# A change to a kernel

A Trainium2 kernel in raw Bass. Each change is traced through the code before it is run; then its result is given, and at the end why.

## The inputs

From the reference program:

~~~python
kernel_name = 'mk_xattn_seq_d1_seqx_r4_088bf2'
_drawn_inputs = setup_inputs
def setup_inputs(seed: int=0):
    np.random.seed(seed)
    _w = jnp.asarray
    def _rec_inputs():
        import jax
        import jax.numpy as jnp
        _rk = jax.random.key(seed)
        x = -0.000719 + 1.001 * jax.random.normal(jax.random.fold_in(_rk, 1), (8, 112, 320), jnp.float32)
        _lenS = 112 - jax.random.randint(jax.random.fold_in(_rk, 7), (8,), 0, max(1, 112 // 4) + 1, jnp.int32)
        _lenS2 = 375 - jax.random.randint(jax.random.fold_in(_rk, 8), (8,), 0, max(1, 375 // 4) + 1, jnp.int32)
        _ctx_2048P = jax.random.normal(jax.random.fold_in(_rk, 11), (8, 16, 512), jnp.float32)
        _ctx_2048c = jax.random.dirichlet(jax.random.fold_in(_rk, 511), 0.3 * jnp.ones((16,), jnp.float32), (8, 375))
        _ctx_2048t = jnp.einsum('bsk,bkd->bsd', _ctx_2048c, _ctx_2048P)
        _ctx_2048t = _ctx_2048t * jax.lax.rsqrt(jnp.mean(jnp.square(_ctx_2048t)) + 1e-12) * 0.953939
        ctx_2048 = 0.00257118 + 0.99863 * (_ctx_2048t + 0.3 * jax.random.normal(jax.random.fold_in(_rk, 611), (8, 375, 512), jnp.float32))
        fside_S_0 = jax.random.uniform(jax.random.fold_in(_rk, 12), (112,), jnp.float32, 0.0, 0.999706)
        return (x, ctx_2048, fside_S_0)
    x, ctx_2048, fside_S_0 = _rec_inputs()
    def _L0_xattn_setup():
        import jax, jax.numpy as jnp
        import numpy as np
        HEADS = 20
        NUM_TOKENS = 4
        IP_SCALE = 1.0
        SEM_SCALE = 0.5
        RESCALE = 1.0
        EPS = 1e-12
        def _l2norm(x, axis=-1):
            n = jnp.sqrt(jnp.sum(x * x, axis=axis, keepdims=True))
            return x / jnp.maximum(n, EPS)
        key = jax.random.key(seed)
        ks = jax.random.split(key, 10)
        B, S, C = (2, 256, 320)
        T, E = (81, 512)
        inp = {'hidden_states': jax.random.normal(ks[0], (B, S, C), jnp.float32), 'encoder_hidden_states': jax.random.normal(ks[1], (B, T, E), jnp.float32), 'spatial_mask': jax.random.uniform(ks[2], (S,), jnp.float32), 'W_q': jax.random.normal(ks[3], (C, C), jnp.float32) * C ** (-0.5), 'W_k': jax.random.normal(ks[4], (E, C), jnp.float32) * E ** (-0.5), 'W_v': jax.random.normal(ks[5], (E, C), jnp.float32) * E ** (-0.5), 'W_k_ip': jax.random.normal(ks[6], (E, C), jnp.float32) * E ** (-0.5), 'W_v_ip': jax.random.normal(ks[7], (E, C), jnp.float32) * E ** (-0.5), 'W_out': jax.random.normal(ks[8], (C, C), jnp.float32) * C ** (-0.5), 'b_out': jnp.zeros((C,), jnp.float32)}
        return inp
    _L0_xattn_all = _L0_xattn_setup()
    _L0_xattn_in = {k: v for k, v in _L0_xattn_all.items() if k in ('W_q', 'W_k', 'W_v', 'W_k_ip', 'W_v_ip', 'W_out', 'b_out')}
    del _L0_xattn_all
    return {'x': x, 'ctx_2048': ctx_2048, 'fside_S_0': fside_S_0, 'L0_xattn_W_q': _L0_xattn_in['W_q'], 'L0_xattn_W_k': _L0_xattn_in['W_k'], 'L0_xattn_W_v': _L0_xattn_in['W_v'], 'L0_xattn_W_k_ip': _L0_xattn_in['W_k_ip'], 'L0_xattn_W_v_ip': _L0_xattn_in['W_v_ip'], 'L0_xattn_W_out': _L0_xattn_in['W_out'], 'L0_xattn_b_out': _L0_xattn_in['b_out']}
def setup_inputs(seed=0):
    import zlib
    import numpy as np
    out = dict(_drawn_inputs(seed))
    spreads = {'L0_xattn_b_out': (0.0, 0.1)}
    factors = {}
    for name, (base, spread) in spreads.items():
        noise = np.random.default_rng([zlib.crc32(name.encode()), seed]).standard_normal(out[name].shape)
        drawn = base * np.exp(spread * noise) if base else spread * noise
        out[name] = jnp.asarray(drawn.astype(out[name].dtype))
    for name, factor in factors.items():
        out[name] = (out[name] * factor).astype(out[name].dtype)
    return out
~~~

## The kernel

This version passes the check below. Parts that the changes do not touch are left out, as marked.

~~~python
import numpy as np
import concourse.bass as bass
from concourse import mybir
from contextlib import ExitStack
B, S, C, E = 8, 112, 320, 512
NTOK, NIP = 375, 4
T = NTOK - NIP
H, D = 20, 16
NG = 5
TP = 384
KW = T + 1
KH = KW // 2
KT = 2 * TP
IP0 = KW
EPS = 1e-12
NP = NTOK + 1
MV = 22
ROWS = (128, 128, T - 256)
CW = (128, 128, 64)
GOFF = (0, 384, 640)
STACK = ((0, 3), (1, 2), (2, 1))
FILLS = 17
FIRST, REST = 2, 6
HH = 10
K0 = (len(STACK) + 6) * 16
WARM = 15
KQ = (len(STACK) + 6) * 16
def kq(b):
    return KQ * (b // 3) + (16 * len(STACK) if b % 3 == 0 else KQ + 16)
def spread(core, *others):
    keyed = []
    for w, units in enumerate((core,) + others):
        keyed += [((k + 0.5) / len(units), w, u) for k, u in enumerate(units)]
    return [u for _, _, u in sorted(keyed, key=lambda t: (t[0], t[1]))]
def flat(units):
    return [v for u in units for v in (u if isinstance(u, list) else [u])]
ROUNDS = ("S0 K0 m g m K1 S1 m v S2 m G0 m",
          "S0 m g m K2 m S1 v m S2 G1 m",
          "S0 m T0 T1 g m r0 G2 m S1 m pw v S2 m V0",
          "Kr S0 r1 m g m V1 m S1 m m v r2 S2 mT z V2",
          "p E g pT v cT S0 S1 o S2")
EARLY = ("K0 S0 m g m S1 K1 S2 m m m",
         "S0 m g m S1 K2 m S2 v m m",
         "S0 m g m S1 m v S2 V0 m m",
         "Kr S0 m g m V1 m S1 m m v S2 mT V2",
         "E g2 g1 S0 g0 S1 v S2")
LATE = "p S0 g2 g1 pT g0 S1 v cT S2 o"
LAST = ("S0 g2 S1 g1 g0 S2 v T0 T1",
        "S0 r0 pw g2 S1 g1 g0 S2 v",
        "S0 r1 g2 S1 g1 r2 g0 S2 v",
        "S0 z g2 S1 g1 p g0 S2 v pT T0'",
        "g2 cT r0' pw' g1 o g0 r1' v vW r2' z' p'")
def master_schedule():
    def split(b):
        return [("E", b, 0), ("El", b, 0), ("E", b, 1), ("El", b, 1)]
    qs = [[("q", c, n) for c in range(3)] for n in range(2)]
    order = [("w", 0)] + split(0) + qs[0]
    order += [("K", 0, c) for c in range(3)] + [("Kr", 0), ("w", 1)] + qs[1] + [("kip", c) for c in range(3)] + [("vip",)] + split(1)
    order += [("G", 0, i) for i in range(3)] + [("K", 1, c) for c in range(3)] + [("Kr", 1)]
    side = [("V", 0, 0), ("V", 0, 1), ("V", 0, 2)] + [("qip", b) for b in range(B)]
    side = spread(side, [("max", 0, h) for h in range(H)])
    cut = side.index(("qip", 3))
    order += side[:cut] + split(2) + side[cut:]
    order += [("mT", 0), ("G", 1, 0), ("G", 1, 1), ("St", 0, 0), ("G", 1, 2), ("St", 0, 1), ("St", 0, 2)]
    for b in range(B):
        n, f = b + 1, b - 1
        maxes = iter([("max", n, h) for h in range(H)])
        for r, words in enumerate(LAST if n == B else ROUNDS if b else EARLY):
            g = NG * b + r
            unit = {"S0": ("St", g + 1, 0), "S1": ("St", g + 1, 1), "S2": ("St", g + 1, 2)} if g + 1 < NG * B else {}
            if g:
                unit.update({"v": ("pv", g - 1)})
            if n < B:
                unit.update({"V0": ("V", n, 0), "V1": ("V", n, 1), "V2": ("V", n, 2), "mT": ("mT", n)})
            if b and n < B:
                unit.update({"G0": ("G", n, 0), "G1": ("G", n, 1), "G2": ("G", n, 2)})
            if n + 1 < B:
                unit.update({"K0": ("K", n + 1, 0), "K1": ("K", n + 1, 1), "K2": ("K", n + 1, 2), "Kr": ("Kr", n + 1)})
            if b:
                unit.update({"T0": ("T", f, 0), "T1": ("T", f, 1), "pw": ("pw", f, 0), "r0": ("r", f, 0, 0), "r1": ("r", f, 0, 1),
                             "r2": ("r", f, 0, 2), "z": ("z", f, 0), "p": ("p", f, 0), "pT": ("pT", f), "cT": ("cT", f),
                             "o": ("o", f)})
            if n == B:
                unit.update({"vW": ("vW", b)})
                unit.update({"T0'": ("T", b, 0), "pw'": ("pw", b, 0), "r0'": ("r", b, 0, 0), "r1'": ("r", b, 0, 1),
                             "r2'": ("r", b, 0, 2), "z'": ("z", b, 0), "p'": ("p", b, 0)})
            if b in (B - 3, B - 2) and r == NG - 1:
                words = LATE
            for w in words.split():
                if w == "g":
                    order += [("gram", g, j) for j in (2, 1, 0)]
                elif w in ("g2", "g1", "g0"):
                    order.append(("gram", g, int(w[1])))
                elif w == "m":
                    order += [u for u in [next(maxes, None)] if u and n < B]
                elif w == "E":
                    order += split(b + 3) if b + 3 < B else []
                elif w in unit:
                    order.append(unit[w])
    b = B - 1
    order += [("pv", NG * B - 1), ("T", b, 1), ("vWo", b), ("end", 0), ("pw", b, 1), ("cT", b), ("ot", b), ("end", 1), ("z", b, 1), ("end", 2)]
    order += [("pT", b), ("o", b)]
    return order
def behind(order):
    out, held = [], []
    for u in order:
        if u[0] in ("K", "G") and u[1] >= 2:
            out, held = out + held, [u]
        else:
            out.append(u)
            if u[0] in ("max", "gram", "mT", "o"):
                out, held = out + held, []
    return out + held
RING = ("K", "G", "V", "T", "pT", "cT", "o", "max", "mT")
NR = 3
PRO = ("q", "kip", "vip", "qip")
def heads(b, i):
    return slice(0, H) if b < B - 1 else (slice(0, 12), slice(12, H))[i]
def build(nc, xT, xr, ctxT, ctxip, mask, wq, wk, wv, wkip, wvip, wout, bout, ident_d, hm_q, hm_v, krow, out):
    f32, bf16 = mybir.dt.float32, mybir.dt.bfloat16
    ALU = mybir.AluOpType
    ACT = mybir.ActivationFunctionType
    AX = mybir.AxisListType
    order = master_schedule()
    seq = {u: n for n, u in enumerate([u for u in order if u[0] in RING])}
    posp = {u: n for n, u in enumerate([u for u in order if u[0] in PRO])}
    kd = nc.dram_tensor("kd", [2, 3, C, TP], bf16, kind="Internal").ap()
    qd = nc.dram_tensor("qd", [2, 3, 4, C, S], bf16, kind="Internal").ap()
    vd = nc.dram_tensor("vd", [B, NIP, C], f32, kind="Internal").ap()
    ctx = ExitStack()
    with ctx:
        def sb(name, shape, dt=f32):
            return ctx.enter_context(nc.sbuf_tensor(name, shape, dt))
        def sem(name):
            return ctx.enter_context(nc.semaphore(name))
# ... lines 136 to 155 left out
        ET_IP = sb("ET_IP", [128, 4, B * NIP])
# ... lines 157 to 163 left out
        ident = sb("ident", [128, 128])
# ... lines 165 to 171 left out
        OT = [sb(f"OT{i}", [128, NG, S]) for i in range(2)]
        R = sb("R", [S, H, 32])
# ... lines 174 to 181 left out
        tn = sb("tn", [S, H, D])
        pTs = sb("pTs", [H * NIP, S])
        cTs = sb("cTs", [128, 3, S])
# ... lines 185 to 193 left out
        vr = [vx[0:H * NIP, C * i:C * i + C] for i in range(2)]
# ... lines 195 to 203 left out
        P = [ctx.enter_context(nc.psum_tensor(f"P{i}", [128, 512], f32)) for i in range(2)]
        Y = [ctx.enter_context(nc.psum_tensor(f"Y{i}", [128, 512], f32)) for i in range(2)]
        O = ctx.enter_context(nc.psum_tensor("O", [128, 512], f32))
        PR = [ctx.enter_context(nc.psum_tensor(f"PR{i}", [128, 512], f32)) for i in range(NR)]
# ... lines 208 to 236 left out
        s_xr = [sem(f"s_xr{i}") for i in range(2)]
        s_ring = sem("s_ring")
        s_free = [sem(f"s_free{i}") for i in range(NR)]
        s_kh = sem("s_kh")
        s_kres = sem("s_kres")
# ... lines 242 to 244 left out
        s_ms = sem("s_ms")
        s_mr = [sem(f"s_mr{i}") for i in range(2)]
        s_st = sem("s_st")
        s_exp = sem("s_exp")
        s_er = sem("s_er")
        s_gram = sem("s_gram")
        s_P = sem("s_P")
        s_S = sem("s_S")
        s_o = sem("s_o")
        s_pv = sem("s_pv")
        s_ot = sem("s_ot")
        s_R = sem("s_R")
        s_sd = sem("s_sd")
        s_clamp = sem("s_clamp")
        s_rd = sem("s_rd")
        s_tn = sem("s_tn")
        s_nip = sem("s_nip")
        s_zs = sem("s_zs")
        s_zx = sem("s_zx")
        s_z = sem("s_z")
        s_ze = sem("s_ze")
        s_zr = sem("s_zr")
        s_pl = sem("s_pl")
        s_p = sem("s_p")
        s_pTs = sem("s_pTs")
        s_cTs = sem("s_cTs")
        s_vp = sem("s_vp")
        s_va = sem("s_va")
        s_xb = sem("s_xb")
        s_fin = sem("s_fin")
        s_out = [sem(f"s_out{i}") for i in range(2)]
        s_d = sem("s_d")
        s_a = sem("s_a")
        def transposed(b, n):
            cut = 3 if b == B - 1 else 4
            return (0, cut) if n == 0 else (cut, NG)
        def filled(eng, u):
            eng.wait_ge(s_ring, seq[u] + 1)
        def freed(eng, n):
            eng.wait_ge(s_free[n % NR], n // NR + 1)
        block = ctx.enter_context(nc.Block())
        def written(b):
            return 64 * b
        def q_written(eng, halves=2):
            for n in range(halves):
                eng.wait_ge(s_qw[n], 16 * 3)
        @block.sync
        def _(sp):
            def load_q(b):
                o = 0
                arrived = s_kr[b % 3] if b else s_k0
                for i, n in STACK:
                    for _ in range(n):
                        sp.dma_start(qst[b % 3][o:o + D, :, :].rearrange("d h s -> d (h s)"),
                                     qd[b // 4, i, b % 4].rearrange("(d h) s -> d (h s)", d=D)).then_inc(arrived, 16)
                        o += D
            def load_k(b):
                o = 0
                for i, n in STACK:
                    sp.dma_start(kst[b % 3][o:o + D * n, :, :].rearrange("d h t -> d (h t)"),
                                 kd[b % 2, 0:n].rearrange("j (d h) t -> (j d) (h t)", d=D)).then_inc(s_kr[b % 3], 16)
                    o += D * n
            def load_k_first():
                for hs, arrived in ((slice(0, HH), s_k0), (slice(HH, H), s_kr[0])):
                    o = 0
                    for i, n in STACK:
                        sp.dma_start(kst[0][o:o + D * n, hs, :],
                                     kd[0, 0:n].rearrange("j (d h) t -> (j d) h t", d=D)[:, hs, :]).then_inc(arrived, 16)
                        o += D * n
            def load_e(b):
                if b < B:
                    filled(sp, ("K", b - 1, 2))
                    sp.dma_start(et[:, :, :], ctxT[b]).then_inc(s_et, 16)
            def load_x(n):
                for c in range(3):
                    sp.dma_start(xT_s[0:CW[c], c, 448 * n:448 * n + 448],
                                 xT[128 * c:128 * c + CW[c], 448 * n:448 * n + 448]).then_inc(s_x[n], 16)
            load_x(0)
            sp.dma_start(wk_s, wk.rearrange("(c p) n -> p c n", p=128)).then_inc(s_wk, 16)
            sp.dma_start(et[:, :, :], ctxT[0]).then_inc(s_et, 16)
            load_x(1)
            ip = [(ET_IP[:, :, :], ctxip), (hq[:, :, :], hm_q), (wkip_s, wkip.rearrange("(c p) n -> p c n", p=128)),
                  (wvip_s, wvip.rearrange("(c p) n -> p c n", p=128))]
            first = [(kst[0][96:99, :, :], krow.rearrange("r (h t) -> r h t", h=H)), (ident[:, :], ident_d)]
            rest = [(hv[:, :], hm_v), (mask_s[:, :], mask), (bias[:, :], bout.partition_broadcast(S))]
            rest += [(wo_s[0:CW[c], c, :], wout[128 * c:128 * c + CW[c], :]) for c in range(3)]
            assert len(first) == FIRST and len(rest) == REST
            for u in order:
                if u[0] == "q":
                    c, n, w = u[1], u[2], CW[u[1]]
# ... lines 335 to 357 left out
                elif u[0] == "K" and u[2] == 2:
# ... lines 359 to 361 left out
                    if b >= 2:
                        sp.wait_ge(s_kr[(b - 2) % 3], kq(b - 2))
                        if b == 2:
                            sp.wait_ge(s_k0, K0)
                    for c in range(2):
                        sp.dma_start(kd[b % 2, :, 128 * c:128 * c + 128, :].rearrange("j p t -> p j t"),
# ... lines 368 to 371 left out
                if u[0] == "Kr":
# ... lines 373 to 377 left out
                    if b >= 3:
                        sp.wait_ge(s_st, 3 * NG * (b - 2))
                        filled(sp, ("max", b - 3, H - 1))
                    if b == 1:
# ... lines 382 to 397 left out
                if u[0] == "St" and u[1] % NG == 1 and u[2] == 0 and u[1] // NG < B - 2:
                    b = u[1] // NG + 2
                    if b > 2:
                        sp.wait_ge(s_st, 3 * NG * (b - 2))
                        filled(sp, ("max", b - 3, H - 1))
                    load_q(b)
                if u[0] == "St" and u[1] % NG == 0 and u[2] == 0:
# ... lines 405 to 407 left out
                    if b >= 2:
                        filled(sp, ("cT", b - 2))
                    sp.dma_start(vr[b % 2], vd[b].unsqueeze(0).broadcast_to([H, NIP, C])).then_inc(s_vr[b % 2], 16)
                    if b >= 2:
                        sp.wait_ge(s_fin, b - 1)
# ... lines 413 to 423 left out
        def _(pool):
            fills = [0]
            def fill(region, value):
                pool.memset(region, value).then_inc(s_set, 1)
                fills[0] += 1
                pool.wait_ge(s_set, fills[0])
# ... lines 430 to 450 left out
            def link(ins):
                chain[0] += 1
                ins.then_inc(s_pl, 1)
                pool.wait_ge(s_pl, chain[0])
            for u in order:
# ... lines 456 to 472 left out
                if u[0] == "gram" and u[2] < 2 and u[1] < NG * B - 1:
                    g, j = u[1], u[2]
                    total = pa[g % 2]
                    pool.wait_ge(s_P, 3 * g + 3 - j)
                    if j == 0:
                        pool.wait_ge(s_S, 2 * g + 1)
# ... lines 479 to 485 left out
                if u[0] == "T":
# ... lines 487 to 489 left out
                    if i == 0:
                        pool.wait_ge(s_vr[b % 2], 16 * (b // 2 + 1))
                        pool.tensor_tensor(vr[b % 2], vr[b % 2], hv[:, :], ALU.mult).then_inc(s_vb, 1)
                    if (b, i) != (B - 1, 1) and (i == 1 or b == B - 1):
                        hs = heads(b, i)
# ... lines 495 to 505 left out
                if u[0] in ("r", "p"):
# ... lines 507 to 515 left out
                    elif u[3] == 0:
# ... lines 517 to 519 left out
                        pool.tensor_tensor(tn[:, hs, :], R[:, hs, 0:D], rden[:, hs].unsqueeze(2).broadcast_to([S, w, D]),
                                           ALU.mult).then_inc(s_tn, 1)
                    elif u[3] == 1:
                        if b == 0:
# ... lines 524 to 541 left out
        def _(act):
            for c in range(3):
                act.dma_start(wq_s[0:CW[c], c, :], wq[128 * c:128 * c + CW[c], :]).then_inc(s_x[0], 16)
            act.dma_start(wv_s, wv.rearrange("(c p) n -> p c n", p=128)).then_inc(s_wr_, 16)
            for u in order:
                k = u[0]
                bank = PR[seq[u] % NR] if k in RING else None
                if u == ("w", 0):
                    act.wait_ge(s_wk, 16)
                    act.activation(wk2[:, :, :], wk_s[:, :, 256:C], ACT.Copy)
                    act.activation(wkh[:, :, :], wk_s[:, :, 0:256], ACT.Copy).then_inc(s_wh, 1)
                elif u == ("w", 1):
                    act.wait_ge(s_wr_, 16)
                    act.activation(wvh[:, :, :], wv_s, ACT.Copy).then_inc(s_wh, 1)
                elif k == "E":
                    b, sl = u[1], slice(2 * u[2], 2 * u[2] + 2)
                    act.wait_ge(s_et, 16 * (b + 1))
                    if b >= 2:
                        filled(act, ("V", b - 2, 2))
                    act.activation(eh[b % 2][:, sl, :], et[:, sl, :], ACT.Copy).then_inc(s_eh, 1)
                elif k in PRO:
                    act.wait_ge(s_pp, posp[u] + 1)
# ... lines 564 to 568 left out
                    elif k == "kip":
                        act.activation(kipT[0:CW[u[1]], u[1], :], src[0:CW[u[1]], 0:32], ACT.Copy).then_inc(s_pa, 1)
                    elif k == "vip":
                        act.activation(vip, src[0:32, 0:C], ACT.Copy).then_inc(s_pa, 1)
                    else:
                        act.activation(Sip[:, u[1], :], src[0:S, 0:80], ACT.Copy).then_inc(s_pa, 1)
                elif k == "K":
                    b, c, w = u[1], u[2], (KW, KW, KH)[u[2]]
                    filled(act, u)
                    if b:
                        act.wait_ge(s_kw, written(b))
                    act.activation(ks[:, 0, TP * c:TP * c + w], bank[:, 0:w], ACT.Copy).then_inc(s_kh, 1)
                elif k == "G":
                    b, i, r = u[1], u[2], ROWS[u[2]]
                    filled(act, u)
                    if b == 0:
                        act.wait_ge(s_set, FILLS)
                    if b >= 2:
                        act.wait_ge(s_gram, 3 * NG * (b - 1))
                    a = min(128, T - 128 * i)
                    act.activation(Gh[b % 2][0:r, GOFF[i]:GOFF[i] + a], bank[0:r, 0:a], ACT.Copy)
                    rest = T - 128 * i - a
                    if rest:
                        act.activation(Gh[b % 2][0:r, GOFF[i] + a:GOFF[i] + a + rest], bank[0:r, a:a + rest],
                                              ACT.Copy, scale=2.0)
                    if b >= 2:
                        act.wait_ge(s_pv, NG * (b - 1))
                    act.activation(Vt[b % 2][0:r, i, :, 16:20],
                                   bank[0:r, IP0 - 128 * i:NP - 128 * i].unsqueeze(1).broadcast_to([r, H, NIP]),
                                   ACT.Copy).then_inc(s_gh, 1)
                elif k == "V":
                    b, i, r = u[1], u[2], ROWS[u[2]]
                    filled(act, u)
                    if b >= 2:
                        act.wait_ge(s_pv, NG * (b - 1))
                    act.activation(Vt[b % 2][0:r, i, :, 0:D], bank[0:r, 0:C].rearrange("p (h d) -> p h d", d=D),
                                   ACT.Copy).then_inc(s_free[seq[u] % NR], 1)
                elif k == "St":
                    g, c = u[1], u[2]
                    act.wait_ge(s_st, 3 * g + c + 1)
# ... lines 609 to 613 left out
                    if g >= 2:
                        act.wait_ge(s_gram, 3 * (g - 1))
                    act.activation(er[g % 2][:, 448 * c:448 * c + 448], e, ACT.Copy).then_inc(s_er, 1)
                elif k == "pv":
                    g = u[1]
                    b, r = divmod(g, NG)
                    act.wait_ge(s_pv, g + 1)
                    if b >= 2:
                        filled(act, ("T", b - 2, 1))
                    sl = (g % 4) * S
                    act.activation(OT[b % 2][:, r, :], O[:, sl:sl + S], ACT.Copy).then_inc(s_ot, 1)
                elif k == "T":
                    b, n = u[1], u[2]
                    filled(act, u)
                    if b:
                        act.wait_ge(s_p, b)
                    lo, hi = transposed(b, n)
                    act.activation(R[:, 4 * lo:4 * hi, :], bank[0:S, 0:128 * (hi - lo)].rearrange("p (h d) -> p h d", d=32),
                                   ACT.Copy).then_inc(s_free[seq[u] % NR], 1)
                elif k == "z":
                    hs = heads(u[1], u[2])
                    act.wait_ge(s_z, u[1] + u[2] + 1)
                    act.activation(pe_[:, hs, :], z[:, hs, :], ACT.Exp).then_inc(s_ze, 1)
                elif k == "vW":
                    act.wait_ge(s_vp, 1)
                    filled(act, ("K", u[1], 2))
                    act.wait_ge(s_el, 2 * B)
                    for c, w in enumerate(CW):
                        last = act.activation(vrT[0:w, c, :], P[1][0:w, 80 * c:80 * c + 80], ACT.Copy)
                    last.then_inc(s_va, 1)
                elif k == "ot":
                    act.wait_ge(s_vp, 2)
                    act.activation(vrWo, P[0][0:80, 0:C], ACT.Copy).then_inc(s_va, 1)
                elif k == "pT":
                    filled(act, u)
                    act.activation(pTs[:, :], bank[0:80, 0:S], ACT.Copy).then_inc(s_free[seq[u] % NR], 1)
                elif k == "cT":
                    filled(act, u)
                    act.activation(cTs[:, 0:2, :], bank[:, 0:2 * S].rearrange("p (c s) -> p c s", c=2), ACT.Copy)
                    act.activation(cTs[0:64, 2, :], bank[0:64, 2 * S:3 * S], ACT.Copy).then_inc(s_free[seq[u] % NR], 1)
        @block.vector
        def _(dve):
            chain = [0]
            def link(ins):
                chain[0] += 1
                ins.then_inc(s_d, 1)
                dve.wait_ge(s_d, chain[0])
            dve.memset(O[:, :], 0.0).then_inc(s_o, 1)
            for u in behind(order):
                k = u[0]
                bank = PR[seq[u] % NR] if k in RING else None
                if k == "El" and u[1] < 2:
                    b, sl = u[1], slice(2 * u[2], 2 * u[2] + 2)
                    dve.wait_ge(s_eh, 2 * b + u[2] + 1)
                    dve.tensor_tensor(el[b % 2][:, sl, :], et[:, sl, :], eh[b % 2][:, sl, :].bitcast(f32),
                                      ALU.subtract).then_inc(s_el, 1)
                if u == ("w", 0):
                    dve.wait_ge(s_wh, 1)
                    dve.tensor_tensor(wkl[:, :, :], wk_s[:, :, 0:256], wkh[:, :, :].bitcast(f32), ALU.subtract).then_inc(s_wl, 1)
                if u == ("w", 1):
                    dve.wait_ge(s_wh, 2)
                    dve.tensor_tensor(wvl[:, :, :], wv_s, wvh[:, :, :].bitcast(f32), ALU.subtract).then_inc(s_wl, 1)
                if k == "q":
                    c, n, w = u[1], u[2], CW[u[1]]
                    i = posp[u]
                    dve.wait_ge(s_pa, i + 1)
# ... lines 680 to 686 left out
                elif u == ("V", 0, 0):
                    dve.wait_ge(s_wi, 16 * 4)
                    dve.tensor_tensor(sq[:, :, :], ET_IP[:, :, :], ET_IP[:, :, :], ALU.mult).then_inc(s_sq, 1)
                    for c, w in enumerate(CW):
                        dve.wait_ge(s_pa, posp[("kip", c)] + 1)
                        src = kipT[0:w, c, :].rearrange("p (b n) -> p b n", b=B).unsqueeze(2).broadcast_to([w, B, H, NIP])
# ... lines 693 to 695 left out
                elif k == "K":
                    b, c, w = u[1], u[2], (KW, KW, KH)[u[2]]
                    dve.wait_ge(s_kh, 3 * b + c + 1)
                    if c == 0 and b >= 2:
                        dve.wait_ge(s_ksp, b - 1)
                    dve.tensor_tensor(kr[:, TP * c:TP * c + w], bank[:, 0:w], ks[:, 0, TP * c:TP * c + w],
                                      ALU.subtract).then_inc(s_kres, 1)
                    dve.wait_ge(s_kres, 3 * b + c + 1)
                    dve.sem_inc(s_free[seq[u] % NR], 1)
                    if b == 0:
                        if c == 0:
# ... lines 707 to 710 left out
                elif k == "G":
# ... lines 712 to 720 left out
                    if rest:
                        low = dve.scalar_tensor_tensor(gl[0:r, o + a:o + a + rest], bank[0:r, a:a + rest], 2.0,
                                                       gh[0:r, o + a:o + a + rest].bitcast(f32), ALU.mult, ALU.subtract)
                    low.then_inc(s_free[seq[u] % NR], 1)
                elif k == "max":
                    b, h = u[1], u[2]
                    filled(dve, u)
                    dve.tensor_reduce(mx[b % 2][:, h:h + 1], bank[0:S, 0:T], AX.X, ALU.max).then_inc(s_free[seq[u] % NR], 1)
                elif k == "mT":
                    b = u[1]
# ... lines 731 to 734 left out
                    link(dve.tensor_scalar(ma[:, 0, :], p, -1.0, None, ALU.mult))
                    dve.scalar_tensor_tensor(mr[:, :], p, -1.0, ma[:, 0, :], ALU.mult, ALU.subtract).then_inc(s_free[seq[u] % NR], 1)
                    freed(dve, seq[u])
                    link(dve.tensor_copy(ma[:, 1, :], mr[:, :]))
                    dve.tensor_tensor(ma[:, 2, :], mr[:, :], ma[:, 1, :], ALU.subtract).then_inc(s_ms, 1)
                elif k == "gram":
# ... lines 741 to 749 left out
                    dve.tensor_tensor((pz, pm, pa[g % 2])[j], eb[g % 3][:, 448 * j:448 * j + 448], Y[y % 2][:, 0:448],
                                      ALU.mult).then_inc(s_P, 1)
                elif k == "T" and u == ("T", 0, 1):
                    dve.wait_ge(s_nq, 3)
# ... lines 754 to 758 left out
                elif k == "end":
# ... lines 760 to 762 left out
                    if u[1] == 0:
# ... lines 764 to 767 left out
                        dve.tensor_tensor(tn[:, hs, :], R[:, hs, 0:D], rden[:, hs].unsqueeze(2).broadcast_to([S, w, D]),
                                          ALU.mult).then_inc(s_tn, 1)
                        link(dve.tensor_tensor(zz, R[:, hs, 16:20],
                                               nip[:, NIP * b:NIP * b + NIP].unsqueeze(1).broadcast_to([S, w, NIP]), ALU.mult))
# ... lines 772 to 788 left out
                elif k in ("r", "p"):
# ... lines 790 to 796 left out
                    elif u[3] == 0:
# ... lines 798 to 801 left out
                        if b:
                            dve.wait_ge(s_tn, b)
                        dve.reciprocal(rden[:, hs], R[:, hs, 20]).then_inc(s_rd, 1)
                    elif u[3] == 2:
# ... lines 806 to 809 left out
                elif k == "o":
# ... lines 811 to 813 left out
                    rr = res[b % 2][:, :]
                    dve.tensor_tensor(rr, bank[0:S, 0:C], rr, ALU.add).then_inc(s_free[seq[u] % NR], 1)
                    freed(dve, seq[u])
                    dve.sem_inc(s_fin, 1)
# ... lines 818 to 822 left out
        def _(pe):
            def mm(o, st, mv, start, stop, **kw):
                return pe.matmul(o, st, mv, start=start, stop=stop, **kw)
            pe.wait_ge(s_set, 1)
            for _ in range(WARM):
                mm(Y[1][:, 0:448], Gh[0][:, 0:128], Gh[0][:, 0:448], True, True)
            for u in order:
# ... lines 830 to 869 left out
                elif k == "K":
# ... lines 871 to 881 left out
                    else:
                        for i in range(4):
                            for n in range(2):
                                last = mm(bank[64 * n:64 * n + 64, 0:KH], wk2[:, i, :], et[:, i, KH * n:KH * n + KH], i == 0, i == 3)
                    last.then_inc(s_ring, 1)
                elif k == "G":
                    b, j, r = u[1], u[2], ROWS[u[2]]
                    d = bank[0:r, 0:NP - 128 * j]
                    for i in range(4):
# ... lines 891 to 894 left out
                        last = mm(d, tl[:, sl], th[:, ml], False, i == 3)
                    last.then_inc(s_ring, 1)
                elif k == "V":
                    b, j, r = u[1], u[2], ROWS[u[2]]
# ... lines 899 to 901 left out
                    for i in range(4):
                        mm(bank[0:r, 0:C], eh[b % 2][:, i, sl], wvh[:, i, :], i == 0, False)
                        mm(bank[0:r, 0:C], eh[b % 2][:, i, sl], wvl[:, i, :], False, False)
                        last = mm(bank[0:r, 0:C], el[b % 2][:, i, sl], wvh[:, i, :], False, i == 3)
                    last.then_inc(s_ring, 1)
                elif k == "max":
                    b, h = u[1], u[2]
                    if b == 0 and h == 0:
                        pe.wait_ge(s_k0, K0)
                    if h == (0 if b else HH):
                        pe.wait_ge(s_kr[b % 3], kq(b))
                    mm(bank[0:S, 0:T], qst[b % 3][0:96, h, :], kst[b % 3][0:96, h, 0:T], True, True).then_inc(s_ring, 1)
                elif k == "mT":
                    b = u[1]
                    if b == 0:
                        pe.wait_ge(s_w, 16 * FIRST)
                    freed(pe, seq[("max", b, H - 1)])
                    pe.transpose(bank[0:H, 0:S], mx[b % 2][:, :], ident[0:S, 0:S]).then_inc(s_ring, 1)
                elif k == "St":
                    g, c = u[1], u[2]
# ... lines 922 to 926 left out
                    if n >= 2:
                        pe.wait_ge(s_exp, n - 1)
                    if r == 0 and c == 0:
                        pe.wait_ge(s_mr[b % 2], 48 * (b // 2 + 1))
                    for j in range(4):
                        h = 4 * r + j
                        last = mm(P[n % 2][:, S * j:S * j + S], kst[b % 3][0:99, h, 128 * c:128 * c + 128],
                                  qst[b % 3][:, h, :], True, True)
                    last.then_inc(s_st, 1)
                elif k == "gram":
                    g, j = u[1], u[2]
                    b, r = divmod(g, NG)
                    y = 3 * g + 2 - j
                    if y >= 2:
                        pe.wait_ge(s_P, y - 1)
                    if j == 2 and r == 0:
                        freed(pe, seq[("G", b, 2)])
                    if j == 2:
                        pe.wait_ge(s_er, 3 * g + 3)
                    d = Y[y % 2][:, 0:448]
                    for i in range(j + 1):
                        o = GOFF[i] + 128 * (j - i)
                        mv = er[g % 2][:, 448 * i:448 * i + 448]
                        mm(d, Gh[b % 2][:, o:o + 128], mv, i == 0, False)
                        last = mm(d, Gl[b % 2][:, o:o + 128], mv, False, i == j)
                    last.then_inc(s_gram, 1)
                elif k == "pv":
                    g = u[1]
                    b, r = divmod(g, NG)
                    if g == 0:
                        pe.wait_ge(s_nq, 3)
                    if r == 0:
                        freed(pe, seq[("V", b, 2)])
                    if g:
                        pe.wait_ge(s_ot, g)
                    sl = (g % 4) * S
                    for c in range(3):
                        for j in range(4):
                            mm(O[32 * j:32 * j + MV, sl:sl + S], Vt[b % 2][:, c, 4 * r + j, :],
                               eb[g % 3][:, 448 * c + S * j:448 * c + S * j + S], c == 0, False)
                    parts = [pa[g % 2]] if g < NG * B - 1 else [pa[g % 2], pm, pz]
                    for n, part in enumerate(parts):
                        if g < NG * B - 1:
                            pe.wait_ge(s_S, 2 * g + 2)
                        else:
                            pe.wait_ge(s_P, 3 * g + n + 1)
                        for j in range(4):
                            last = mm(O[32 * j:32 * j + MV, sl:sl + S], usel[:, :],
                                      part[:, S * j:S * j + S], False, n + 1 == len(parts))
                    last.then_inc(s_pv, 1)
                elif k == "T":
                    b, n = u[1], u[2]
                    lo, hi = transposed(b, n)
                    pe.wait_ge(s_ot, NG * b + hi)
                    for r in range(lo, hi):
                        last = pe.transpose(bank[0:S, 128 * (r - lo):128 * (r - lo) + 128], OT[b % 2][:, r, :], ident[:, :])
                    last.then_inc(s_ring, 1)
                elif k == "pT":
                    b = u[1]
                    pe.wait_ge(s_p, b + (2 if b == B - 1 else 1))
                    pe.transpose(bank[0:80, 0:S], pe_[:, :, :].rearrange("p h n -> p (h n)"), ident[0:S, 0:S]).then_inc(s_ring, 1)
                elif k == "cT":
                    b = u[1]
                    pe.wait_ge(s_vb, b + 1)
                    pe.wait_ge(s_tn, b + (2 if b == B - 1 else 1))
                    if b < B - 1:
                        freed(pe, seq[("pT", b)])
                    t = tn[:, :, :].rearrange("p h d -> p (h d)")
                    for c in range(3):
                        o = bank[0:CW[c], S * c:S * c + S]
                        last = mm(o, t[:, 128 * c:128 * c + CW[c]], ident[0:S, 0:S], True, b == B - 1)
                        if b < B - 1:
                            last = mm(o, vr[b % 2][:, 128 * c:128 * c + CW[c]], pTs[:, :], False, True)
                    last.then_inc(s_ring, 1)
                elif k == "vW":
                    b = u[1]
                    pe.wait_ge(s_vb, b + 1)
                    pe.wait_ge(s_exp, 3 * NG * B)
                    for c in range(3):
                        last = pe.transpose(P[1][0:CW[c], 80 * c:80 * c + 80], vr[b % 2][:, 128 * c:128 * c + CW[c]], ident[0:80, 0:80])
                    last.then_inc(s_vp, 1)
                elif k == "vWo":
                    b = u[1]
                    pe.wait_ge(s_va, 1)
                    for c in range(3):
                        last = mm(P[0][0:80, 0:C], vrT[0:CW[c], c, :], wo_s[0:CW[c], c, :], c == 0, c == 2)
                    last.then_inc(s_vp, 1)
                elif k == "ot":
                    b = u[1]
                    n = seq[("o", b)]
                    freed(pe, n - NR)
                    freed(pe, seq[("cT", b)])
                    for c in range(3):
                        mm(PR[n % NR][0:S, 0:C], cTs[0:CW[c], c, :], wo_s[0:CW[c], c, :], c == 0, False)
                elif k == "o" and u[1] == B - 1:
                    b = u[1]
                    pe.wait_ge(s_va, 2)
                    freed(pe, seq[("pT", b)])
                    mm(bank[0:S, 0:C], pTs[:, :], vrWo, False, True).then_inc(s_ring, 1)
                elif k == "o":
                    b = u[1]
                    if b == 0:
                        pe.wait_ge(s_w2, 16 * REST)
                    freed(pe, seq[("cT", b)])
                    for c in range(3):
                        last = mm(bank[0:S, 0:C], cTs[0:CW[c], c, :], wo_s[0:CW[c], c, :], c == 0, c == 2)
                    last.then_inc(s_ring, 1)
def kernel(x, ctx_2048, fside_S_0, L0_xattn_W_q, L0_xattn_W_k, L0_xattn_W_v, L0_xattn_W_k_ip, L0_xattn_W_v_ip,
           L0_xattn_W_out, L0_xattn_b_out):
    import ml_dtypes
    import concourse.bacc as bacc
    from concourse.bass_utils import run_bass_kernel_spmd
    x = np.asarray(x)
    ctxv = np.asarray(ctx_2048)
    c = np.arange(3 * 128)
    by_d = np.arange(C).reshape(H, D).T.reshape(C)
    hm_q = ((c.reshape(3, 128).T[:, :, None] % H == np.arange(H)) & (c.reshape(3, 128).T[:, :, None] < C)).astype(np.float32)
    hm_v = (np.arange(H * NIP)[:, None] // NIP == np.arange(C)[None, :] // D).astype(np.float32)
    ctxT = np.zeros((B, 128, 4, NP), np.float32)
    cols = ctxv.transpose(0, 2, 1).reshape(B, 4, 128, NTOK).transpose(0, 2, 1, 3)
# ... lines 1047 to 1067 left out
    }
    nc = bacc.Bacc("TRN2", target_bir_lowering=False, num_devices=1)
    args = {n: nc.dram_tensor(n, a.shape, mybir.dt.from_np(a.dtype), kind="ExternalInput").ap() for n, a in arrays.items()}
    out = nc.dram_tensor("out", (B, S, C), mybir.dt.float32, kind="ExternalOutput").ap()
# ... lines 1072 to 1075 left out
~~~

## The check

Each version is built for the chip and then run in the instruction-level simulator with its race detector on. The run must end, and the outputs must be finite and agree with the reference within bounds. A version can fail by a data race, a semaphore race, a deadlock, NaN or inf, wrong values, a read of memory that it has not written, or a refusal by the build. The simulator fills memory that was never written with NaN and refuses most reads of bytes that still belong to an earlier tile.

## Change 1, to the kernel above

~~~diff
--- before.py
+++ after.py
@@ -36,19 +36,19 @@
     return [v for u in units for v in (u if isinstance(u, list) else [u])]
 ROUNDS = ("S0 K0 m g m K1 S1 m v S2 m G0 m",
           "S0 m g m K2 m S1 v m S2 G1 m",
-          "S0 m T0 T1 g m r0 G2 m S1 m pw v S2 m V0",
+          "S0 m g2 T0 T1 g1 g0 m r0 G2 m S1 m pw v S2 m V0",
           "Kr S0 r1 m g m V1 m S1 m m v r2 S2 mT z V2",
           "p E g pT v cT S0 S1 o S2")
-EARLY = ("K0 S0 m g m S1 K1 S2 m m m",
+EARLY = ("m S0 m K1 g m S1 m S2 m",
          "S0 m g m S1 K2 m S2 v m m",
          "S0 m g m S1 m v S2 V0 m m",
          "Kr S0 m g m V1 m S1 m m v S2 mT V2",
-         "E g2 g1 S0 g0 S1 v S2")
-LATE = "p S0 g2 g1 pT g0 S1 v cT S2 o"
+         "E g v S0 S1 S2")
+LATE = "p g pT v S0 cT S1 S2 o"
 LAST = ("S0 g2 S1 g1 g0 S2 v T0 T1",
         "S0 r0 pw g2 S1 g1 g0 S2 v",
         "S0 r1 g2 S1 g1 r2 g0 S2 v",
-        "S0 z g2 S1 g1 p g0 S2 v pT T0'",
+        "S0 z g2 p S1 g1 g0 S2 v pT T0'",
         "g2 cT r0' pw' g1 o g0 r1' v vW r2' z' p'")
 def master_schedule():
     def split(b):
@@ -61,7 +61,7 @@
     side = spread(side, [("max", 0, h) for h in range(H)])
     cut = side.index(("qip", 3))
     order += side[:cut] + split(2) + side[cut:]
-    order += [("mT", 0), ("G", 1, 0), ("G", 1, 1), ("St", 0, 0), ("G", 1, 2), ("St", 0, 1), ("St", 0, 2)]
+    order += [("mT", 0)] + [("G", 1, i) for i in range(3)] + [("St", 0, 0), ("St", 0, 1), ("K", 2, 0), ("St", 0, 2)]
     for b in range(B):
         n, f = b + 1, b - 1
         maxes = iter([("max", n, h) for h in range(H)])
@@ -98,7 +98,8 @@
                 elif w in unit:
                     order.append(unit[w])
     b = B - 1
-    order += [("pv", NG * B - 1), ("T", b, 1), ("vWo", b), ("end", 0), ("pw", b, 1), ("cT", b), ("ot", b), ("end", 1), ("z", b, 1), ("end", 2)]
+    order += [("pv", NG * B - 1), ("T", b, 1), ("cT0", b), ("vWo", b, 0), ("end", 0), ("pw", b, 1)]
+    order += [("cT", b), ("ot", b, 0), ("vWo", b, 1), ("ot", b, 1), ("end", 1), ("z", b, 1), ("end", 2)]
     order += [("pT", b), ("o", b)]
     return order
 def behind(order):
@@ -269,6 +270,8 @@
         s_pTs = sem("s_pTs")
         s_cTs = sem("s_cTs")
         s_vp = sem("s_vp")
+        s_cp = sem("s_cp")
+        s_ca = sem("s_ca")
         s_va = sem("s_va")
         s_xb = sem("s_xb")
         s_fin = sem("s_fin")
@@ -641,12 +644,19 @@
                     for c, w in enumerate(CW):
                         last = act.activation(vrT[0:w, c, :], P[1][0:w, 80 * c:80 * c + 80], ACT.Copy)
                     last.then_inc(s_va, 1)
-                elif k == "ot":
+                elif k == "vWo" and u[2] == 1:
                     act.wait_ge(s_vp, 2)
                     act.activation(vrWo, P[0][0:80, 0:C], ACT.Copy).then_inc(s_va, 1)
                 elif k == "pT":
                     filled(act, u)
                     act.activation(pTs[:, :], bank[0:80, 0:S], ACT.Copy).then_inc(s_free[seq[u] % NR], 1)
+                elif k == "cT0":
+                    act.wait_ge(s_cp, 1)
+                    act.activation(cTs[:, 0, :], Y[0][:, 0:S], ACT.Copy).then_inc(s_ca, 1)
+                elif k == "cT" and u[1] == B - 1:
+                    filled(act, u)
+                    act.activation(cTs[:, 1, :], bank[:, S:2 * S], ACT.Copy)
+                    act.activation(cTs[0:64, 2, :], bank[0:64, 2 * S:3 * S], ACT.Copy).then_inc(s_free[seq[u] % NR], 1)
                 elif k == "cT":
                     filled(act, u)
                     act.activation(cTs[:, 0:2, :], bank[:, 0:2 * S].rearrange("p (c s) -> p c s", c=2), ACT.Copy)
@@ -985,18 +995,29 @@
                     b = u[1]
                     pe.wait_ge(s_p, b + (2 if b == B - 1 else 1))
                     pe.transpose(bank[0:80, 0:S], pe_[:, :, :].rearrange("p h n -> p (h n)"), ident[0:S, 0:S]).then_inc(s_ring, 1)
+                elif k == "cT0":
+                    b = u[1]
+                    pe.wait_ge(s_P, 3 * NG * B)
+                    pe.wait_ge(s_tn, b + 1)
+                    t = tn[:, :, :].rearrange("p h d -> p (h d)")
+                    pe.transpose(Y[0][:, 0:S], t[:, 0:128], ident[0:S, 0:S]).then_inc(s_cp, 1)
+                elif k == "cT" and u[1] == B - 1:
+                    b = u[1]
+                    pe.wait_ge(s_tn, b + 2)
+                    t = tn[:, :, :].rearrange("p h d -> p (h d)")
+                    for c in (1, 2):
+                        last = pe.transpose(bank[0:CW[c], S * c:S * c + S], t[:, 128 * c:128 * c + CW[c]], ident[0:S, 0:S])
+                    last.then_inc(s_ring, 1)
                 elif k == "cT":
                     b = u[1]
                     pe.wait_ge(s_vb, b + 1)
-                    pe.wait_ge(s_tn, b + (2 if b == B - 1 else 1))
-                    if b < B - 1:
-                        freed(pe, seq[("pT", b)])
+                    pe.wait_ge(s_tn, b + 1)
+                    freed(pe, seq[("pT", b)])
                     t = tn[:, :, :].rearrange("p h d -> p (h d)")
                     for c in range(3):
                         o = bank[0:CW[c], S * c:S * c + S]
-                        last = mm(o, t[:, 128 * c:128 * c + CW[c]], ident[0:S, 0:S], True, b == B - 1)
-                        if b < B - 1:
-                            last = mm(o, vr[b % 2][:, 128 * c:128 * c + CW[c]], pTs[:, :], False, True)
+                        mm(o, t[:, 128 * c:128 * c + CW[c]], ident[0:S, 0:S], True, False)
+                        last = mm(o, vr[b % 2][:, 128 * c:128 * c + CW[c]], pTs[:, :], False, True)
                     last.then_inc(s_ring, 1)
                 elif k == "vW":
                     b = u[1]
@@ -1008,15 +1029,19 @@
                 elif k == "vWo":
                     b = u[1]
                     pe.wait_ge(s_va, 1)
-                    for c in range(3):
+                    for c in ((0, 1), (2,))[u[2]]:
                         last = mm(P[0][0:80, 0:C], vrT[0:CW[c], c, :], wo_s[0:CW[c], c, :], c == 0, c == 2)
-                    last.then_inc(s_vp, 1)
+                    if u[2]:
+                        last.then_inc(s_vp, 1)
                 elif k == "ot":
-                    b = u[1]
+                    b, part = u[1], u[2]
                     n = seq[("o", b)]
-                    freed(pe, n - NR)
-                    freed(pe, seq[("cT", b)])
-                    for c in range(3):
+                    if part == 0:
+                        freed(pe, n - NR)
+                        pe.wait_ge(s_ca, 1)
+                    else:
+                        freed(pe, seq[("cT", b)])
+                    for c in ((0,), (1, 2))[part]:
                         mm(PR[n % NR][0:S, 0:C], cTs[0:CW[c], c, :], wo_s[0:CW[c], c, :], c == 0, False)
                 elif k == "o" and u[1] == B - 1:
                     b = u[1]
~~~

### Trace

1. Hunks in order.
- `ROUNDS[2]`: `g2` moves ahead of `T0 T1`; `g1 g0` follow. `Y`, `s_P`, `s_gram`.
- `EARLY[0]`: `K0` removed, words reordered. `EARLY[4]` and `LATE` reordered: `g` and `v` earlier, `S` later.
- `LAST[3]`: `p` moves ahead of `S1 g1`.
- Prologue: `("G",1,0..2)`, `St0`, `St1`, `("K",2,0)`, `St2`. Ring positions, `behind`.
- Tail: new `cT0`; `vWo` and `ot` split in two.
- New semaphores `s_cp`, `s_ca`.
- ACT: the `vrWo` copy moves to `("vWo",7,1)`; new copy `Y[0]` to `cTs[:,0]`; `cT` for b=7 copies columns 1 and 2.
- PE: `cT0` transposes into `Y[0]`; `cT` for b=7 becomes transposes; `vWo` and `ot` split.

2. Counts. The old `EARLY` holds 5+4+4+7 = 20 `m`. The new first line "m S0 m K1 g m S1 m S2 m" holds 5, so there are still 20. `("K",2,0)` appears once, in the prologue, then K1 (round 0) and K2 (round 1). The sequence 0, 1, 2 holds for `s_kh >= 3*b+c+1`. Gram order stays 2, 1, 0 in every line.

3. Can `behind` hold `("K",2,0)` long enough to block the ring? With n the ring number of `("K",2,0)`: `St(0,2)`, then `max(1,0)` = n+1, `St(1,0)`, `max(1,1)` = n+2, `K(2,1)` = n+3. DVE order: `max(1,0)`, release K(2,0), `max(1,1)`, K(2,1) held, `gram(0,2)`, release. K(2,1) reuses the bank of n, which DVE frees after `max(1,0)`, and that needs only ring n+1. K(2,1) is released after `gram(0,2)`, which PE issues before ring n+4. The ring-entry wait on PE lies in lines 830 to 869, which are left out. In `ROUNDS[2]`, G2 is still followed by `m`. No cycle forms from the hold.

4. Does `("K",2,0)` this early lack an input? ACT waits `s_kw >= written(2)` = 128. The `kd` writes for batches 0 and 1 sit at their `K` units, all earlier in the prologue. DVE waits `s_ksp >= 1`, whose increment is in left-out lines. `split(2)` already precedes the unit, and `load_e(3)` waits for `("K",2,2)`, so `et` still holds batch 2. `max(1,0)` waits `s_kr[1] >= kq(1)` = 160 = 48 + 96 + 16. The `load_q` trigger at `St(1,0)` is for b=2, so `m` ahead of `S0` does not starve it.

5. Do `eb` slots survive "E g v S0 S1 S2"? At g=4: grams read `er[0]`, `pv(3)` reads `eb[0]`, `St(5,*)` targets slot 5%3 = 2. The ACT copy into `er[1]` waits `s_gram >= 3*(5-1)` = 12, met by gram(3). The word order matches `ROUNDS[4]` up to `v`. In the new `LATE`, `pT` precedes `cT`, which precedes `o`, and PE waits `freed(pT)` and `freed(cT)` as printed. Gram(g,2) waits `s_er >= 3g+3`, produced in the previous round. This order is satisfiable.

6. `ROUNDS[2]` at b=1, g=7. `T(0,0)` waits `s_ot >= 4` and `T(0,1)` waits `s_ot >= 5`. `pv(4)` ran in round 0 of b=1 and `pv(5)` in round 1, so both counts are reachable before `g2`. Gram(7,2) uses `Y[21%2]` after `s_P >= 20`. The counts are met from earlier units.

7. `LAST[3]`: `("p",6,0)` follows `z` (ACT, `s_ze`) and now precedes `S1`. It depends on `z`, which is first in the round after `S0`. The handlers for `p` are left out. `pT(6)` still follows it and waits `s_p >= 7`.

8. Is the new `cT0` write of `Y[0]` ordered against the last DVE read? Gram(39,j) has y = 117+2-j: j=2 uses `Y[1]`, j=1 uses `Y[0]`, j=0 uses `Y[1]`. `pe.wait_ge(s_P, 3*NG*B)` = 120 is the count after all 120 DVE products, so every read of `Y[0]` is complete. ACT reads `Y[0][:, 0:S]` after `s_cp >= 1`, attached to the transpose itself. Shape: input `t[:,0:128]` is [112,128], output [128,112], fp32 on both sides; `ident[0:S,0:S]`. Legal, and of the same form as the `T` transposes.

9. Does `s_tn >= b+1` = 8 cover heads 0 to 7? Pool increments `s_tn` once per `("r",b,0,0)` for b=0..7, giving 8; `("end",0)` on DVE gives the 9th. `heads(7,0)` is 0:12, columns 0:192, which contains 0:128. Could the DVE increment be the 8th? `("end",0)` reads `R` heads 12:20, written after `T(7,1)`, which needs `pv(39)`. `pv(39)` waits `s_P` up to 120, a DVE count, not a pool count. The waits of `end` at lines 760 to 767 are left out, so the order of the two increments is not printed. Pool's `r0'` write is issued in the middle of the last round. This wait is the least closed of the new ones. The `end` write touches columns 192:320, disjoint from the `cT0` read.

10. ACT overwrites `cTs[:,0,:]` in `cT0`; the earlier reader is `o(6)` on PE. `o(6)` precedes `cT0` in PE order. The Trainium skill, "PSUM — Partial Sum Buffer", states that matmuls start and complete in program order. `s_cp` fires at completion of the later transpose, and ACT waits on it. The same chain through `s_ring` guards columns 1 and 2.

11. `cT(7)` waits `s_tn >= 9` and writes [128,112] at columns 112:224 and [64,112] at 224:336. ACT reads exactly those regions, not column block 0. The dropped `s_vb` wait guarded `vr`, which this branch does not read, and `vW` keeps its own wait. No unwritten PSUM is read.

12. Accumulation groups. The tail ring is T(7,1) = m, cT = m+1, pT = m+2, o = m+3. `ot` part 0 writes bank (m+3)%3, the bank of T(7,1), after `freed(pe, n-NR)` and `s_ca >= 1`, with start at c=0. Between it and `o` PE writes `P[0]` (vWo 1, no start) and the `pT` bank, both different banks. `vWo` part 0 starts `P[0]`; between its parts PE writes the `cT` bank and the `o` bank. A start flag clears bits only in its own bank, per the same page. Part 1 adds on partitions 0:80, as before. Both sums are complete.

13. Tail waits. ACT order: pv(39), T(7,1), cT0, pw, cT, `vrWo` copy, z, pT. The copy waits `s_vp >= 2`: 1 from `vW`, 2 from vWo part 1, which follows `ot` 0, needing `s_ca` from an earlier ACT unit. `ot` 1 waits `freed(cT)`, also earlier on ACT. PE `cT0` precedes `end 0` and needs only counts 120 and 8; ACT's `T(7,1)` copy precedes `cT0`, so `end 0` is not blocked. `s_va` reaches 1 then 2 in ACT order. Any left-out handlers that unpack `vWo` or `ot` tuples are not printed. No cycle appears.

14. Weighing. No certain fault was found. The riskiest new access is the PE transpose into `Y[0]` reading `tn`: the bank is closed by `pe.wait_ge(s_P, 3 * NG * B)`, and the data by `pe.wait_ge(s_tn, b + 1)`, subject to the increment order of step 9. Next come schedule moves that rely on left-out waits. The forecast is a pass.

Verdict before the run: it passes the check (chance of passing: 70 in 100).

### Result

The version passed the check. It also gave the right result on a Trainium2 chip.

## Why change 1 passed

A near version failed with a data race:

~~~text
PsumBankConflict: PSUM bank conflict (core 0): PE WRITE(PR1) and the earlier Activation READ(PR1) both use PSUM bank 6, partitions 0-31, and nothing orders them: the earlier instruction is Activation instruction #482 and engine PE is only synchronized with Activation instructions through #481.
Prior Instruction I-2112 : ACT Activation wait:S[s_cp]>=1 out=[dt.float32@cTs_set:[[336, 128], [1, 112]]] in=[dt.float32@PR1_set:[[512, 128], [1, 112]], 0, 1, 0] func=ActivationFunctionType.Copy  update:S[s_ca]++1
[cut]
~~~

From that version to this one:

~~~diff
--- before.py
+++ after.py
@@ -653,5 +653,5 @@
                 elif k == "cT0":
                     act.wait_ge(s_cp, 1)
-                    act.activation(cTs[:, 0, :], PR[seq[("cT", u[1])] % NR][:, 0:S], ACT.Copy).then_inc(s_ca, 1)
+                    act.activation(cTs[:, 0, :], Y[0][:, 0:S], ACT.Copy).then_inc(s_ca, 1)
                 elif k == "cT" and u[1] == B - 1:
                     filled(act, u)
@@ -998,9 +998,8 @@
                 elif k == "cT0":
                     b = u[1]
-                    n = seq[("cT", b)]
-                    freed(pe, n - NR)
+                    pe.wait_ge(s_P, 3 * NG * B)
                     pe.wait_ge(s_tn, b + 1)
                     t = tn[:, :, :].rearrange("p h d -> p (h d)")
-                    pe.transpose(PR[n % NR][:, 0:S], t[:, 0:128], ident[0:S, 0:S]).then_inc(s_cp, 1)
+                    pe.transpose(Y[0][:, 0:S], t[:, 0:128], ident[0:S, 0:S]).then_inc(s_cp, 1)
                 elif k == "cT" and u[1] == B - 1:
                     b = u[1]
~~~

The likeliest break was the early transpose `cT0`, which adds another PSUM-to-SBUF hand-over to the tail. The near version put it in columns 0:112 of the ring bank of `cT`, `PR1`. ACT then read `PR1` after `s_cp >= 1` (I-2112, update `s_ca`). The later PE write is not named in the message; the order gives it. `("cT", 7)` is ring unit 277 of 280, bank 277 % 3 = 1, and the two ring units after it, `pT` and `o`, use the other two banks, so the only printed PE writes into `PR1` after `cT0` are the `cT` transposes into columns 112:336. PE's `pe.wait_ge(s_ca, 1)` stands in `ot` part 0, after `("cT", b)` in the order, so nothing ordered the pair.

The rule comes from the message and from the Trainium skill, "PSUM — Partial Sum Buffer": two engines in one bank and quadrant collide even at disjoint columns, so the guard goes by bank.

In the kernel before the change, ACT read that bank only after `filled(act, u)`, when all three column blocks were complete.

This version transposes into `Y[0]`. `pe.wait_ge(s_P, 3 * NG * B)` asks for 120, all DVE reads of the `Y` banks, so the write is ordered. ACT's read waits on `s_cp`, and no printed PE unit after `cT0` writes `Y[0]`, so the read has the bank alone. The chip run gave the right result as well.

The trace in hindsight. The forecast was right, and step 8 decided it: `s_P >= 120` before the `Y[0]` write, `s_cp` before ACT's read. It did not state the half that the near version broke, that no later PE write enters `Y[0]` during ACT's read. Steps 2 and 13 hold a false detail, and neither changes the verdict. Step 2 counts the `m` words of the old `EARLY` as 5+4+4+7; the lines hold 5+5+5+5, and only the total of 20 is right. Step 13 lists `pw` in ACT's order, but the printed ACT block has no branch for `pw`. Steps 3, 4, 7, 9 and 13 rested on left-out lines: the ring-entry wait, `s_ksp`, the `p` and `end` handlers. Step 9's doubt, whether DVE's `s_tn` increment could be the 8th, raised no semaphore race in the run; the ordering line is not printed. The run ending settles the cycle questions of steps 3 and 13.

To carry over. When part of a PSUM result is produced and copied out early, list every later PE write into the same bank and quadrant, at any columns, and find what orders it after the reader's copy, such as a wait on the reader's semaphore, or confirm that the early part has a bank that PE no longer writes.
